# A change to a kernel

A Trainium2 kernel in raw Bass. Each change is traced through the code before it is run; then its result is given, and at the end why.

## The inputs

From the reference program:

~~~python
kernel_name = 'mk_gnn_resnorm_d2_gnn_r16_17e3e7'
~~~

The reference program's inputs, by name, type and shape:

~~~text
x: float32 [1250, 512]
src: int32 [21250]
dst: int32 [21250]
edge_attr_64: float32 [21250, 64]
L0_gnn_t0: float32 [1]
L0_gnn_mw1_0: float32 [512, 1024]
L0_gnn_mb1_0: float32 [1024]
L0_gnn_mlg_0: float32 [1024]
L0_gnn_mlb_0: float32 [1024]
L0_gnn_mw2_0: float32 [1024, 512]
L0_gnn_mb2_0: float32 [512]
L0_gnn_t1: float32 [1]
L0_gnn_mw1_1: float32 [512, 1024]
L0_gnn_mb1_1: float32 [1024]
L0_gnn_mlg_1: float32 [1024]
L0_gnn_mlb_1: float32 [1024]
L0_gnn_mw2_1: float32 [1024, 512]
L0_gnn_mb2_1: float32 [512]
L0_gnn_t2: float32 [1]
L0_gnn_mw1_2: float32 [512, 1024]
L0_gnn_mb1_2: float32 [1024]
L0_gnn_mlg_2: float32 [1024]
L0_gnn_mlb_2: float32 [1024]
L0_gnn_mw2_2: float32 [1024, 512]
L0_gnn_mb2_2: float32 [512]
L0_gnn_lng_1: float32 [512]
L0_gnn_lnb_1: float32 [512]
L0_gnn_lng_2: float32 [512]
L0_gnn_lnb_2: float32 [512]
L0_gnn_cw: float32 [1536, 512]
L0_gnn_cb: float32 [512]
L1_gnn_W1: float32 [1088, 512]
L1_gnn_b1: float32 [512]
L1_gnn_W2: float32 [512, 512]
L1_gnn_b2: float32 [512]
L1_gnn_W3: float32 [1024, 512]
L1_gnn_b3: float32 [512]
L1_gnn_W4: float32 [512, 512]
L1_gnn_b4: float32 [512]
L1_gnn_gamma: float32 [512]
L1_gnn_beta: float32 [512]
~~~

## The kernel

This version passes the check below. Parts that the changes do not touch are left out, as marked.

~~~python
import concourse.bass as bass
from concourse import mybir
from contextlib import ExitStack
F32 = mybir.dt.float32
F32R = mybir.dt.float32r
BF16 = mybir.dt.bfloat16
F16 = mybir.dt.float16
I32 = mybir.dt.int32
ALU = mybir.AluOpType
ACT = mybir.ActivationFunctionType
AX = mybir.AxisListType
P = 128
N, H, E, ED = 1250, 512, 21250, 64
NT = (N + P - 1) // P
NP = NT * P
LAST = N - (NT - 1) * P
KC = H // P
H2 = 2 * H
K2 = H2 // P
EP, EJ = 125, E // 125
# ... lines 21 to 23 left out
ROWS = TILES * P
ROW = ED + 4
# ... lines 26 to 32 left out
def carry(eng, S):
    eng.sem_inc(S("carried"), 1)
def r32(ap):
    return ap.bitcast(F32)
CREDIT, DMA_CREDIT = 2, 32
CREDITED_1 = ("onehots pair_counted pair_added h_hi h_lo u_psum u_added parts1 stat1 log1 rstd1 normed g_turned g_relu g_hi g_lo "
              "x_psum x_added parts2 stat2 log2 rstd2 x_normed x_scaled x_shifted x_out").split()
CREDITED_DMA_1 = "old_in0 old_in1 x_stored0 x_stored1".split()
# ... lines 41 to 49 stand in the diff
    return 16 * n + DMA_CREDIT
class Sems:
    def __init__(self, nc, half):
        self.nc, self.half, self.made = nc, half, {}
    def __call__(self, name):
        if name not in self.made:
            self.made[name] = self.nc.alloc_semaphore(name=f"{name}.{self.half}")
        return self.made[name]
    def give_credit(self, eng, compute, dma):
        for name in compute:
            eng.sem_inc(self(name), CREDIT)
        for name in dma:
            eng.sem_inc(self(name), DMA_CREDIT)
# ... lines 63 to 65 left out
def sort_edges(nc, S, K, T, A):
    with ExitStack() as c:
        sb = lambda n, s, d=F32: c.enter_context(nc.sbuf_tensor(n, s, d))
# ... lines 69 to 71 left out
        oh, cum = sb("oh", [EP, NT, EJ]), sb("cum", [EP, NT, EJ])
# ... lines 73 to 86 left out
        with nc.Block() as block:
            @block.sync
            def _(sp):
# ... lines 90 to 94 left out
                sp.dma_start(table_rows.rearrange("(p r) f -> p r f", p=P),
                             dum[:].unsqueeze(1).to_broadcast([P, ROWS // P, ROW])).then_inc(S("table_filled"), 16)
                sp.dma_start(T["x"][0][0:N, :], A["x"]).then_inc(S("x_padded"), 16)
                sp.wait_ge(S("zero_set"), 1)
                sp.dma_start(T["x"][0][N:NP, :], K["zeros"][0:NP - N, :]).then_inc(S("x_padded"), 16)
# ... lines 100 to 102 left out
            def _(pool):
                g = nc.gpsimd
                g.memset(K["ident"][:], 0.0).then_inc(S("ident_0"), 1)
# ... lines 106 to 190 left out
def count_edges(nc, S, K, T):
    with ExitStack() as c:
        sb = lambda n, s, d=F32: c.enter_context(nc.sbuf_tensor(n, s, d))
        oh_src = [sb(f"oh_src{u}", [P, 2, NP], BF16) for u in range(2)]
        oh_dst = [sb(f"oh_dst{u}", [P, 2, P], BF16) for u in range(2)]
        ps = [c.enter_context(nc.psum_tensor(f"pcount{u}", [P, 3 * 512], F32)) for u in range(2)]
        meta, counts = K["meta"], K["counts"]
        PART = TILES // 4
        with nc.Block() as block:
# ... lines 200 to 204 left out
            def pair(eng, q, u):
                v = nc.vector
                eng.wait_ge(S("pair_counted"), at(q - 1))
                for k in range(2):
                    v.tensor_scalar(oh_dst[u][:, k, :], K["iota"][:], meta[:, bass.ds(2 * q + k, 1), 2], None, ALU.is_equal)
                    last = v.tensor_scalar(oh_src[u][:, k, :], K["iota_n"][:], meta[:, bass.ds(2 * q + k, 1), 0], None, ALU.is_equal)
                last.then_inc(S("onehots"), 1)
            def add(eng, q, u):
# ... lines 213 to 232 left out
            def _(pe):
                with pe.Fori(0, PAIRS // 2) as it:
                    for u in range(2):
# ... lines 236 to 238 left out
                        for k in range(2):
                            for j in range(NT):
                                last = nc.tensor.matmul(ps[u][:, j * P:(j + 1) * P], oh_src[u][:, k, j * P:(j + 1) * P],
# ... lines 242 to 244 left out
def split_chunks(nc, S, c, tag, jobs, before=0):
    st = [c.enter_context(nc.sbuf_tensor(f"{tag}_stage{u}_{before}", [P, 1024], F32)) for u in range(2)]
# ... lines 247 to 249 left out
    def load(eng):
        for k, (src, hi, lo) in enumerate(jobs):
            if k >= 2:
                eng.wait_ge(S(f"{tag}_lo"), before + k - 1)
            eng.dma_start(view(k), src).then_inc(S(f"{tag}_in{k % 2}"), 16)
    def high(eng):
        for k, (src, hi, lo) in enumerate(jobs):
            eng.wait_ge(S(f"{tag}_in{k % 2}"), 16 * (before // 2 + k // 2 + 1))
            nc.scalar.copy(hi, view(k)).then_inc(S(f"{tag}_hi"), 1)
    def low(eng, alu, ks=None):
        for k in ks or range(len(jobs)):
            src, hi, lo = jobs[k]
            eng.wait_ge(S(f"{tag}_hi"), before + k + 1)
            alu.tensor_tensor(lo, view(k), r32(hi), ALU.subtract).then_inc(S(f"{tag}_lo"), 1)
# ... lines 264 to 266 left out
def aggregate(nc, S, K, T, A, W, l):
    with ExitStack() as c:
        sb = lambda n, s, d=F32: c.enter_context(nc.sbuf_tensor(f"{n}_{l}", s, d))
# ... lines 270 to 275 left out
        psd, psn, psx = ([c.enter_context(nc.psum_tensor(f"{n}{u}_{l}", [P, 512], F32)) for u in range(2)] for n in ("psd", "psn", "psx"))
# ... lines 277 to 279 left out
        load, high, low = split_chunks(nc, S, c, "w1", [
# ... lines 281 to 283 left out
        with nc.Block() as block:
# ... lines 285 to 317 left out
                v.tensor_scalar(dg[:], K["ident"][:], top[:], None, ALU.mult).then_inc(n("dg_set"), 1)
# ... lines 319 to 378 left out
            def _(pe):
# ... lines 380 to 390 left out
                for k in range(KC):
# ... lines 392 to 395 left out
                    for b, (c0, w) in enumerate(NB):
# ... lines 397 to 399 left out
                        for jj in range(w // P):
                            last = t.matmul(psx[u][:, jj * P:(jj + 1) * P], xc[k % 2][:, c0 // P + jj, :], K["ident"][:],
# ... lines 402 to 404 left out
                        for ps, his, los in ((psd, eh, el), (psn, mh, ml)):
                            for j in range(NT):
                                t.matmul(ps[u][:, 0:w], his[k % 2][:, j, :], K["counts"][:, j, c0:c0 + w], start=j == 0, stop=False)
                                last = t.matmul(ps[u][:, 0:w], los[k % 2][:, j, :], K["counts"][:, j, c0:c0 + w], start=False, stop=j == NT - 1)
                        last.then_inc(n("bank_ready"), 1)
def three(t, ps, hi, lo, wh, wl, n, lhs):
    for k in range(n):
        t.matmul(ps, lhs(hi, k), wh(k), start=k == 0, stop=False)
        t.matmul(ps, lhs(hi, k), wl(k), start=False, stop=False)
        last = t.matmul(ps, lhs(lo, k), wh(k), start=False, stop=k == n - 1)
    return last
def turn_tile(t, ps, x, n, ident):
    for k in range(n):
        last = t.matmul(ps[:, k * P:(k + 1) * P], x[:, k * P:(k + 1) * P], ident, is_transpose=True,
                        start=k % 4 == 0, stop=k % 4 == 3 or k == n - 1, skip_group_check=True)
    return last
def mean_var(nc, eng, x, n, st, mv, S, i, stat, own):
    v = nc.vector
    for h in range(n):
        last = v.bn_stats(st[:, 6 * h:6 * h + 6], x[:, h * 512:(h + 1) * 512])
# ... lines 425 to 428 left out
def rstd(nc, eng, K, mv, S, i, stat, log, done):
    eng.wait_ge(S(stat), at(i + 1))
    nc.scalar.activation(mv[:, 1:2], mv[:, 1:2], ACT.Ln, bias=K["ln_eps"][:]).then_inc(S(log), 1)
    eng.wait_ge(S(log), at(i + 1))
    nc.scalar.activation(mv[:, 1:2], mv[:, 1:2], ACT.Exp, scale=-0.5).then_inc(S(done), 1)
def feed_forward(nc, S, K, T, A, W, l):
    with ExitStack() as c:
        sb = lambda n, s, d=F32: c.enter_context(nc.sbuf_tensor(f"{n}_f{l}", s, d))
# ... lines 437 to 447 left out
        psu = [c.enter_context(nc.psum_tensor(f"psu{u}_f{l}", [P, H2], F32)) for u in range(2)]
        psg = c.enter_context(nc.psum_tensor(f"psg_f{l}", [P, H2], F32))
        psx = [c.enter_context(nc.psum_tensor(f"psx{u}_f{l}", [P, H], F32)) for u in range(2)]
        w2 = rows(A[f"L0_gnn_mw2_{l}"], K2)
        load, high, low = split_chunks(nc, S, c, "w2", [
# ... lines 453 to 457 left out
        with nc.Block() as block:
# ... lines 459 to 473 left out
            def _(act):
# ... lines 475 to 479 left out
                def norm1(i, u):
                    rstd(nc, act, K, mv1[u], S, B + i, "stat1", "log1", "rstd1")
                def relu_g(i, u):
# ... lines 483 to 485 left out
                    for k in range(K2):
                        last = s.activation(gr[:, k * P:(k + 1) * P], psg[:, k * P:(k + 1) * P], ACT.Relu,
# ... lines 488 to 492 left out
                def norm2(i, u):
                    if l:
                        rstd(nc, act, K, mv2[u], S, BR + i, "stat2", "log2", "rstd2")
# ... lines 496 to 532 left out
            def _(dve):
                v = nc.vector
                def first(i, u):
                    dve.wait_ge(S("u_psum"), at(B + i + 1))
                    dve.wait_ge(S("normed"), at(B + i))
                    v.tensor_tensor(uu[:], psu[u][:], W["b1"][:], ALU.add).then_inc(S("u_added"), 1)
                    dve.wait_ge(S("u_added"), at(B + i + 1))
                    dve.wait_ge(S("stat1"), at(B + i))
                    mean_var(nc, dve, uu, 2, st1, mv1[u][:], S, B + i, "stat1", "parts1")
                    dve.wait_ge(S("rstd1"), at(B + i + 1))
                    dve.wait_ge(S("g_turned"), at(B + i - 1))
                    v.tensor_scalar(gg[u][:], uu[:], mv1[u][:, 0:1], mv1[u][:, 1:2], ALU.subtract, ALU.mult).then_inc(S("normed"), 1)
                def second(i, u, half):
                    dve.wait_ge(S("x_psum"), at(B + i + 1))
                    dve.wait_ge(S("x_out"), at(B + i))
                    dve.wait_ge(S(f"x_stored{u}"), dma_at(B // 2 + half))
                    if l == 0:
                        v.tensor_tensor(xn[u][:], psx[u][:], W["b2"][:], ALU.add).then_inc(S("x_out"), 1)
                        return
                    q = BR + i
                    v.tensor_tensor(xr[:], psx[u][:], W["b2"][:], ALU.add).then_inc(S("x_added"), 1)
                    dve.wait_ge(S("x_added"), at(q + 1))
                    dve.wait_ge(S("stat2"), at(q))
                    mean_var(nc, dve, xr, 1, st2, mv2[u][:], S, q, "stat2", "parts2")
                    dve.wait_ge(S("rstd2"), at(q + 1))
                    v.tensor_scalar(xr[:], xr[:], mv2[u][:, 0:1], mv2[u][:, 1:2], ALU.subtract, ALU.mult).then_inc(S("x_normed"), 1)
                    dve.wait_ge(S("x_normed"), at(q + 1))
                    v.tensor_tensor(xr[:], xr[:], W["g2"][:], ALU.mult).then_inc(S("x_scaled"), 1)
                    dve.wait_ge(S("x_scaled"), at(q + 1))
                    v.tensor_tensor(xr[:], xr[:], W["a2"][:], ALU.add).then_inc(S("x_shifted"), 1)
                    dve.wait_ge(S("x_shifted"), at(q + 1))
                    dve.wait_ge(S(f"old_in{u}"), dma_at(BR // 2 + half + 1))
                    v.scalar_tensor_tensor(xn[u][:], xr[:], 0.0, old[u][:], ALU.max, ALU.add).then_inc(S("x_out"), 1)
# ... lines 566 to 575 left out
            def _(pe):
                t = nc.tensor
                def up(i, u):
                    pe.wait_ge(S("h_lo"), at(B + i + 1))
                    pe.wait_ge(S("u_added"), at(B + i - 1))
                    for h in range(2):
                        last = three(t, psu[u][:, h * 512:(h + 1) * 512], hh[u], hl[u],
                                     lambda k: W["w1h"][:, k, h * 512:(h + 1) * 512],
                                     lambda k: W["w1l"][:, k, h * 512:(h + 1) * 512], KC, lambda a, k: a[:, k, :])
                    last.then_inc(S("u_psum"), 1)
                def down(i, u):
                    pe.wait_ge(S("normed"), at(B + i + 1))
                    pe.wait_ge(S("g_relu"), at(B + i))
                    turn_tile(t, psg, gg[u], K2, K["ident"][:]).then_inc(S("g_turned"), 1)
                    pe.wait_ge(S("g_lo"), at(B + i + 1))
                    pe.wait_ge(S("x_out"), at(B + i - 1))
                    three(t, psx[u][:], gh, gl, lambda k: w2h[:, k, :], lambda k: w2l[:, k, :], K2,
                          lambda a, k: a[:, k * P:(k + 1) * P]).then_inc(S("x_psum"), 1)
                up(0, 0)
                pe.wait_ge(S("w2_lo"), KC * (l + 1))
                with pe.Fori(0, NT // 2 - 1) as it:
                    for u in range(2):
                        up(2 * it + u + 1, 1 - u)
                        down(2 * it + u, u)
# ... lines 600 to 613 stand in the diff
        pt, qt = sb("pt", [P, H]), sb("qt", [P, H])
        cb, b1 = sb("cb", [P, H]), sb("b1", [P, H])
        psc = c.enter_context(nc.psum_tensor("psc_j", [P, 3 * H], F32))
        psy = c.enter_context(nc.psum_tensor("psy_j", [P, H], F32))
        psn = c.enter_context(nc.psum_tensor("psn_j", [P, H], F32))
        psp = c.enter_context(nc.psum_tensor("psp_j", [P, H], F32))
        psq = c.enter_context(nc.psum_tensor("psq_j", [P, H], F32))
        cw, w1 = rows(A["L0_gnn_cw"], CC), rows(A["L1_gnn_W1"][0:H2, :], K2)
        load, high, low = split_chunks(nc, S, c, "join", [
            (cw[:, 2 * k:2 * k + 2, :], cwh[:, 2 * k:2 * k + 2, :], cwl[:, 2 * k:2 * k + 2, :]) for k in range(CC // 2)] + [
# ... lines 624 to 659 stand in the diff
                    act.wait_ge(S("p_out"), at(i + 1))
# ... lines 661 to 690 stand in the diff
                    dve.wait_ge(S("y_rstd"), at(i + 1))
                    dve.wait_ge(S("n_turned"), at(i))
                    dve.wait_ge(S("x_kept"), at(i))
                    v.tensor_scalar(xt[:], yy[:], mv[:, 0:1], mv[:, 1:2], ALU.subtract, ALU.mult).then_inc(S("y_norm"), 1)
# ... lines 695 to 716 stand in the diff
                    pool.wait_ge(S("y_norm"), at(i + 1))
                    carry(pool, S)
                    nc.gpsimd.tensor_copy(W["X"][:, bass.ds(i, 1), :], xt[:]).then_inc(S("x_kept"), 1)
# ... lines 720 to 733 stand in the diff
                    pe.wait_ge(S("n_lo"), at(i))
                    turn_tile(t, psn, xt, KC, K["ident"][:]).then_inc(S("n_turned"), 1)
                def parts(i):
                    pe.wait_ge(S("n_lo"), at(i + 1))
                    pe.wait_ge(S("p_out"), at(i))
                    pe.wait_ge(S("q_out"), at(i))
                    three(t, psp[:], nh, nl, lambda k: abh[:, k, :], lambda k: abl[:, k, :], KC,
# ... lines 741 to 756 stand in the diff
    with ExitStack() as c:
        sb = lambda n, s, d=F32: c.enter_context(nc.sbuf_tensor(f"{n}_e", s, d))
        w2h, w2l = sb("w2h", [P, KC, H], F32R), sb("w2l", [P, KC, H], F32R)
        wc = sb("wc", [ED, H])
        wch2 = sb("wch2", [P, H], F32R)
        wcl = sb("wcl", [ED, H], F32R)
        at_rows = [sb(f"at_rows{u}", [P, 4, P]) for u in range(2)]
        attr = sb("attr", [P, 4 * P], F32R)
        G = [sb(f"G{u}", [P, 4, H]) for u in range(2)]
        GI = [sb(f"GI{u}", [P, 4, 2], I32) for u in range(2)]
        zw = [sb(f"zw{u}", [P, H2]) for u in range(2)]
        zh = [sb(f"zh{u}", [P, H2]) for u in range(2)]
        hh, hl = ([sb(f"{n}{u}", [P, KC, 512], F32R) for u in range(2)] for n in ("hh", "hl"))
        mw = [sb(f"mw{u}", [P, H2]) for u in range(2)]
        mx = [sb(f"mx{u}", [P, H2]) for u in range(2)]
        hot = [sb(f"hot{u}", [P, 4, P]) for u in range(2)]
        b2 = sb("b2", [P, H])
        psa = c.enter_context(nc.psum_tensor("psa_e", [P, 512], F32))
        psz = [c.enter_context(nc.psum_tensor(f"psz{u}_e", [P, H2], F32)) for u in range(2)]
        psm = c.enter_context(nc.psum_tensor("psm_e", [P, H2], F32))
        pss = c.enter_context(nc.psum_tensor("pss_e", [P, H], F32))
        w2 = rows(A["L1_gnn_W2"], KC)
        load, high, low = split_chunks(nc, S, c, "edge", [
            (w2[:, 2 * k:2 * k + 2, :], w2h[:, 2 * k:2 * k + 2, :], w2l[:, 2 * k:2 * k + 2, :]) for k in range(2)])
        table = T["table"].rearrange("(t p) f -> p t f", p=P)
        with nc.Block() as block:
            @block.sync
            def _(sp):
                sp.dma_start(wc[:], A["L1_gnn_W1"][H2:H2 + ED, :]).then_inc(S("wc_in"), 16)
                sp.dma_start(b2[:], A["L1_gnn_b2"].partition_broadcast(P)).then_inc(S("edge_b2_in"), 16)
                load(sp)
                with sp.Fori(0, QUADS // 2) as it:
                    for u in range(2):
                        q = 2 * it + u
                        sp.wait_ge(S("attr_turned"), at(q - 1))
                        sp.dma_start(at_rows[u][:, :, 0:ED], table[:, bass.ds(4 * q, 4), 0:ED]).then_inc(S(f"attr_in{u}"), 16)
# ... lines 793 to 801 left out
            def _(pool):
                g = nc.gpsimd
                def index(q, u):
                    pool.wait_ge(S("z_ready"), at(2 * q - 2))
                    carry(pool, S)
                    g.tensor_copy(GI[u][:], K["src_dst"][:, bass.ds(4 * q, 4), :]).then_inc(S("index_copied"), 1)
                    pool.wait_ge(S("index_copied"), at(q + 1))
                    carry(pool, S)
                    for k in range(4):
                        g.indirect_dma_start(out=G[u][:, k, :], out_offset=None, in_=T["src_part"],
                                             in_offset=bass.IndirectOffsetOnAxis(ap=GI[u][:, k, 0:1], axis=0)).then_inc(S(f"src_rows{u}"), 16)
# ... lines 813 to 841 left out
            def _(pe):
                t = nc.tensor
                def turn_attr(q, u, it):
                    pe.wait_ge(S(f"attr_in{u}"), dma_at(it + 1))
                    pe.wait_ge(S("attr_lo"), at(q))
                    for k in range(4):
                        last = t.matmul(psa[:, k * P:(k + 1) * P], at_rows[u][:, k, :], K["ident"][:], is_transpose=True,
                                        start=k == 0, stop=k == 3, skip_group_check=True)
                    last.then_inc(S("attr_turned"), 1)
                def layer1(q, u, it):
                    pe.wait_ge(S(f"dst_rows{u}"), 64 * it + 64)
                    for f in range(2):
# ... lines 854 to 861 left out
                        for a in range(2):
# ... lines 863 to 865 left out
                            last = t.matmul(out, wcl[:, j * P:(j + 1) * P], attr[0:ED, :], start=False, stop=True, skip_group_check=True)
                        last.then_inc(S("z_ready"), 1)
                def layer2(q, u, f):
# ... lines 869 to 872 left out
                    for a in range(2):
                        e0 = (2 * f + a) * P
                        last = three(t, psm[:, a * 512:(a + 1) * 512], hh[u], hl[u], lambda k: w2h[:, k, :], lambda k: w2l[:, k, :],
# ... lines 876 to 889 left out
                def body(q, u, it, back, attrs, more):
                    if more:
                        layer1(q + 1, 1 - u, it + u)
                    if back:
                        sum_up(q - 1, 1 - u, 0)
                    layer2(q, u, 0)
                    if back:
                        sum_up(q - 1, 1 - u, 1)
                    if attrs:
                        turn_attr(q + 2, u, it + 1)
                    layer2(q, u, 1)
# ... lines 901 to 905 left out
            def _(act):
# ... lines 907 to 953 left out
                def body(q, u, it, back, attrs, more):
                    if back:
                        m_exp(q - 1, 1)
                    if more:
                        z_exp(q + 1, 0)
                        z_exp(q + 1, 1)
                    if back:
                        m_r(q - 1, 1)
                    if more:
                        z_r(q + 1, 0)
                        z_r(q + 1, 1)
                        z_hi(q + 1, 1 - u, 0)
                        z_hi(q + 1, 1 - u, 1)
                    m_exp(q, 0)
                    if attrs:
                        attr_high(q + 2)
                    m_r(q, 0)
# ... lines 971 to 974 left out
            def _(dve):
# ... lines 976 to 999 left out
                def m_msg(q, f):
                    n = 2 * q + f
                    dve.wait_ge(S("m_r"), at(n + 1))
                    v.scalar_tensor_tensor(mw[f][:], mw[f][:], 1.0, mx[f][:], ALU.subtract, ALU.mult).then_inc(S("m_msg"), 1)
                def attr_low(q):
                    dve.wait_ge(S("attr_hi"), at(q + 1))
                    v.tensor_tensor(attr[ED:P, :], psa[0:ED, :], r32(attr[0:ED, :]), ALU.subtract).then_inc(S("attr_lo"), 1)
                def onehots(q, u):
                    dve.wait_ge(S("seg_ready"), at(2 * q - 2))
                    for k in range(4):
                        last = v.tensor_scalar(hot[u][:, k, :], K["iota"][:], K["meta"][:, bass.ds(4 * q + k, 1), 2], None, ALU.is_equal)
                    last.then_inc(S("onehot"), 1)
                def add_sums(q, f):
# ... lines 1013 to 1015 left out
                    agg = W["agg"][:, bass.ds(tile, 1), :]
                    dve.wait_ge(S("seg_added"), at(n))
                    v.tensor_tensor(agg, agg, pss[:], ALU.add).then_inc(S("seg_added"), 1)
# ... lines 1019 to 1023 left out
                v.memset(W["agg"][:], 0.0).then_inc(S("agg_zero"), 1)
                dve.wait_ge(S("agg_zero"), 1)
                dve.wait_ge(S("wc_split"), 1)
                v.tensor_tensor(wcl[:], wc[:], r32(wch2[0:ED, :]), ALU.subtract).then_inc(S("wc_split"), 1)
# ... lines 1028 to 1032 left out
                def body(q, u, it, back, attrs, more):
                    if back:
                        m_u(q - 1, 1)
                    if more:
                        z_u(q + 1, 0)
                        z_u(q + 1, 1)
                    if back:
                        m_msg(q - 1, 1)
                        add_sums(q - 1, 0)
                    if more:
                        z_h(q + 1, 0)
                        z_h(q + 1, 1)
                    m_x(q, 0)
                    if back:
                        add_sums(q - 1, 1)
                    onehots(q, u)
                    m_u(q, 0)
                    if attrs:
                        attr_low(q + 2)
                    m_msg(q, 0)
                    m_x(q, 1)
                both(dve, body)
                m_u(QUADS - 1, 1)
                m_msg(QUADS - 1, 1)
                add_sums(QUADS - 1, 0)
                add_sums(QUADS - 1, 1)
def update_nodes(nc, S, K, T, A, W, out):
    with ExitStack() as c:
        sb = lambda n, s, d=F32: c.enter_context(nc.sbuf_tensor(f"{n}_u", s, d))
# ... lines 1062 to 1068 stand in the diff
        ft = [sb(f"ft{u}", [P, H]) for u in range(2)]
        st, mv = sb("st", [P, 6]), sb("mv", [P, 2])
# ... lines 1071 to 1093 stand in the diff
                load(sp)
                for tile, name in ((b3, "b3"), (b4, "b4"), (ga, "gamma"), (be, "beta")):
                    sp.dma_start(tile[:], A[f"L1_gnn_{name}"].partition_broadcast(P)).then_inc(S("upd_rows"), 16)
                whole = out[0:(NT - 1) * P, :].rearrange("(j p) d -> p j d", p=P)
                def store(i, u):
                    sp.wait_ge(S("f_out"), at(i + 1))
                    sp.dma_start(whole[:, bass.ds(i, 1), :], ft[u][:]).then_inc(S(f"f_stored{u}"), 16)
                with sp.Fori(0, NT // 2 - 1) as it:
                    for u in range(2):
                        store(2 * it + u, u)
                store(NT - 2, 0)
                sp.wait_ge(S("f_out"), at(NT))
                sp.dma_start(out[(NT - 1) * P:N, :], ft[1][0:LAST, :]).then_inc(S("f_stored1"), 16)
                for u in range(2):
                    sp.wait_ge(S(f"f_stored{u}"), dma_at(NT // 2))
            @block.gpsimd
# ... lines 1110 to 1211 stand in the diff
        S = Sems(nc, 1)
        sb = lambda n, s, d=F32: ctx.enter_context(nc.sbuf_tensor(n, s, d))
        dram = lambda n, s: nc.dram_tensor(n, s, F32, kind="Internal").ap()
        K = {"ident": sb("ident", [P, P]), "ones": sb("ones", [P, P]), "zeros": sb("zeros", [P, H]),
             "iota": sb("iota", [P, P]), "iota_n": sb("iota_n", [P, NP], F16), "ln_eps": sb("ln_eps", [P, 1]),
             "pair_tile": sb("pair_tile", [P, PAIRS], I32), "meta": sb("meta", [P, TILES, 4]),
             "src_dst": sb("src_dst", [P, TILES, 2], I32)}
        T = {"table": dram("table", (ROWS, ROW)), "x": [dram(f"x{l}", (NP, H)) for l in range(4)],
             "src_part": dram("src_part", (NP, H)), "dst_part": dram("dst_part", (NP, H))}
        with ExitStack() as first:
            s0 = lambda n, s, d=F32: first.enter_context(nc.sbuf_tensor(n, s, d))
            K["counts"] = s0("counts", [P, NT, NP], F32R)
            sort_edges(nc, S, K, T, A)
            count_edges(nc, S, K, T)
            W = {"hT": s0("hT", [P, KC, NP]), "w1h": s0("w1h", [P, KC, H2], F32R), "w1l": s0("w1l", [P, KC, H2], F32R),
                 "b1": s0("b1", [P, H2]), "b2": s0("b2", [P, H]), "g1": s0("g1", [P, K2]), "a1": s0("a1", [P, K2]),
                 "g2": s0("g2", [P, H]), "a2": s0("a2", [P, H])}
            for l in range(3):
                aggregate(nc, S, K, T, A, W, l)
                feed_forward(nc, S, K, T, A, W, l)
        S.close()
        S = Sems(nc, 2)
        W = {"X": sb("X", [P, NT, H]), "agg": sb("agg", [P, NT, H])}
# ... lines 1235 to 1251 left out
~~~

## The check

Each version is built for the chip and then run in the instruction-level simulator with its race detector on. The run must end, and the outputs must be finite and agree with the reference within bounds. A version can fail by a data race, a semaphore race, a deadlock, NaN or inf, wrong values, a read of memory that it has not written, or a refusal by the build. The simulator fills memory that was never written with NaN and refuses most reads of bytes that still belong to an earlier tile.

## Change 1, to the kernel above

~~~diff
--- before.py
+++ after.py
@@ -41,9 +41,9 @@
 CREDITED_2 = ("cat_turned cat_hi cat_lo y_psum y_biased y_added y_parts y_stat y_log y_rstd y_norm x_kept n_turned n_hi n_lo pq_psum p_out q_out "
               "index_copied attr_turned attr_hi attr_lo z_ready z_exp z_min z_u z_ln z_r z_h z_hi z_lo "
               "m_ready m_x m_exp m_min m_u m_ln m_r m_msg onehot seg_ready seg_added "
-              "o_kept o_agg o_turned o_hi o_lo v_psum v_x v_exp v_min v_u v_ln v_r v_out v_turned v_hi v_lo w_psum "
-              "f_base f_y f_parts1 f_stat1 f_log1 f_rstd1 f_norm1 f_scaled f_shifted f_sum f_parts2 f_stat2 f_log2 f_rstd2 f_out").split()
-CREDITED_DMA_2 = "cat_in p_stored q_stored attr_in0 attr_in1 f_stored0 f_stored1".split()
+              "o_kept o_turned o_hi o_lo v_psum v_x v_exp v_min v_u v_ln v_r v_out v_turned v_hi v_lo w_psum "
+              "f_y f_parts1 f_stat1 f_log1 f_rstd1 f_scaled f_sum f_parts2 f_stat2 f_log2 f_rstd2 f_out").split()
+CREDITED_DMA_2 = "cat_in0 cat_in1 p_stored q_stored attr_in0 attr_in1 f_stored0 f_stored1".split()
 def at(n):
     return n + CREDIT
 def dma_at(n):
@@ -600,14 +600,24 @@
                 up(NT - 1, 1)
                 down(NT - 2, 0)
                 down(NT - 1, 1)
+def pipeline(eng, lo, hi, last, body):
+    def straight(s):
+        body(s, lambda o: (s + o) % 2, lambda o: (s + o) // 2, lambda o: 0 <= s + o < NT)
+    for s in range(-1, lo):
+        straight(s)
+    with eng.Fori(0, (hi - lo) // 2) as it:
+        for k in range(2):
+            body(lo + k + 2 * it, lambda o: (lo + k + o) % 2, lambda o: it + (lo + k + o) // 2, lambda o: True)
+    for s in range(hi, last + 1):
+        straight(s)
 def join_layers(nc, S, K, T, A, W):
     with ExitStack() as c:
         sb = lambda n, s, d=F32: c.enter_context(nc.sbuf_tensor(f"{n}_j", s, d))
         CC = 3 * KC
         cwh, cwl = sb("cwh", [P, CC, H], F32R), sb("cwl", [P, CC, H], F32R)
         abh, abl = sb("abh", [P, K2, H], F32R), sb("abl", [P, K2, H], F32R)
-        cat = sb("cat", [P, 4, H])
-        ch, cl = sb("ch", [P, 3 * H], F32R), sb("cl", [P, 3 * H], F32R)
+        cat = [sb(f"cat{u}", [P, 4, H]) for u in range(2)]
+        ch, cl = ([sb(f"{n}{u}", [P, 3 * H], F32R) for u in range(2)] for n in ("ch", "cl"))
         nh, nl = sb("nh", [P, H], F32R), sb("nl", [P, H], F32R)
         yy, xt = sb("yy", [P, H]), sb("xt", [P, H])
         st, mv = sb("st", [P, 6]), sb("mv", [P, 2])
@@ -624,36 +634,37 @@
             (w1[:, 2 * k:2 * k + 2, :], abh[:, 2 * k:2 * k + 2, :], abl[:, 2 * k:2 * k + 2, :]) for k in range(KC)])
         CHUNKS = CC // 2 + KC
         tiles = lambda x: x.rearrange("(j p) d -> p j d", p=P)
+        steps = lambda eng, body: pipeline(eng, 1, NT - 1, NT, body)
         with nc.Block() as block:
             @block.sync
             def _(sp):
-                def bring(i):
-                    sp.wait_ge(S("cat_turned"), at(i))
-                    sp.wait_ge(S("y_added"), at(i))
+                def bring(i, u):
+                    sp.wait_ge(S("cat_turned"), at(i - 1))
+                    sp.wait_ge(S("y_added"), at(i - 1))
                     for l in range(4):
-                        sp.dma_start(cat[:, l, :], tiles(T["x"][l])[:, bass.ds(i, 1), :]).then_inc(S("cat_in"), 16)
+                        sp.dma_start(cat[u][:, l, :], tiles(T["x"][l])[:, bass.ds(i, 1), :]).then_inc(S(f"cat_in{u}"), 16)
                 S.give_credit(sp, CREDITED_2, CREDITED_DMA_2)
-                bring(0)
+                for u in range(2):
+                    bring(u, u)
                 load(sp)
                 sp.dma_start(cb[:], A["L0_gnn_cb"].partition_broadcast(P)).then_inc(S("join_rows"), 16)
                 sp.dma_start(b1[:], A["L1_gnn_b1"].partition_broadcast(P)).then_inc(S("join_rows"), 16)
-                with sp.Fori(1, NT) as i:
-                    bring(i)
+                with sp.Fori(1, NT // 2) as it:
+                    for u in range(2):
+                        bring(2 * it + u, u)
             @block.scalar
             def _(act):
                 s = nc.scalar
                 s.preload_act_table_set(EXP_AND_LOG)
-                def cat_high(i):
+                def cat_high(i, u):
                     act.wait_ge(S("cat_turned"), at(i + 1))
-                    act.wait_ge(S("y_psum"), at(i))
-                    s.copy(ch[:], psc[:]).then_inc(S("cat_hi"), 1)
-                def norm(i):
-                    rstd(nc, act, K, mv, S, i, "y_stat", "y_log", "y_rstd")
+                    act.wait_ge(S("y_psum"), at(i - 1))
+                    s.copy(ch[u][:], psc[:]).then_inc(S("cat_hi"), 1)
                 def x_high(i):
                     act.wait_ge(S("n_turned"), at(i + 1))
                     act.wait_ge(S("pq_psum"), at(i))
                     s.copy(nh[:], psn[:]).then_inc(S("n_hi"), 1)
-                def store_p(i):
+                def store(i):
                     act.wait_ge(S("pq_psum"), at(i + 1))
                     act.wait_ge(S("p_stored"), dma_at(i))
                     s.copy(pt[:], psp[:]).then_inc(S("p_out"), 1)
@@ -661,30 +672,33 @@
                     act.dma_start(tiles(T["src_part"])[:, bass.ds(i, 1), :], pt[:]).then_inc(S("p_stored"), 16)
                     act.wait_ge(S("q_out"), at(i + 1))
                     act.dma_start(tiles(T["dst_part"])[:, bass.ds(i, 1), :], qt[:]).then_inc(S("q_stored"), 16)
-                high(act)
-                cat_high(0)
-                norm(0)
-                with act.Fori(1, NT) as i:
-                    cat_high(i)
-                    x_high(i - 1)
-                    norm(i)
-                    store_p(i - 1)
-                x_high(NT - 1)
-                store_p(NT - 1)
+                def body(s, par, half, has):
+                    if has(1):
+                        cat_high(s + 1, par(1))
+                        if not has(0):
+                            high(act)
+                    if has(-1):
+                        x_high(s - 1)
+                    if has(0):
+                        rstd(nc, act, K, mv, S, s, "y_stat", "y_log", "y_rstd")
+                    if has(-1):
+                        store(s - 1)
+                steps(act, body)
                 act.wait_ge(S("p_stored"), dma_at(NT))
                 act.wait_ge(S("q_stored"), dma_at(NT))
             @block.vector
             def _(dve):
                 v = nc.vector
-                def cat_low(i):
+                def cat_low(i, u):
                     dve.wait_ge(S("cat_hi"), at(i + 1))
-                    v.tensor_tensor(cl[:], psc[:], r32(ch[:]), ALU.subtract).then_inc(S("cat_lo"), 1)
-                def norm(i):
+                    v.tensor_tensor(cl[u][:], psc[:], r32(ch[u][:]), ALU.subtract).then_inc(S("cat_lo"), 1)
+                def norm(i, u, half):
+                    dve.wait_ge(S(f"cat_in{u}"), dma_at(4 * half + 4))
                     dve.wait_ge(S("y_psum"), at(i + 1))
                     dve.wait_ge(S("y_norm"), at(i))
                     v.tensor_tensor(yy[:], psy[:], cb[:], ALU.add).then_inc(S("y_biased"), 1)
                     dve.wait_ge(S("y_biased"), at(i + 1))
-                    v.tensor_tensor(yy[:], yy[:], cat[:, 0, :], ALU.add).then_inc(S("y_added"), 1)
+                    v.tensor_tensor(yy[:], yy[:], cat[u][:, 0, :], ALU.add).then_inc(S("y_added"), 1)
                     dve.wait_ge(S("y_added"), at(i + 1))
                     dve.wait_ge(S("y_stat"), at(i))
                     mean_var(nc, dve, yy, 1, st, mv[:], S, i, "y_stat", "y_parts")
@@ -695,22 +709,23 @@
                 def x_low(i):
                     dve.wait_ge(S("n_hi"), at(i + 1))
                     v.tensor_tensor(nl[:], psn[:], r32(nh[:]), ALU.subtract).then_inc(S("n_lo"), 1)
-                def store_q(i):
+                def dst_part(i):
                     dve.wait_ge(S("pq_psum"), at(i + 1))
                     dve.wait_ge(S("q_stored"), dma_at(i))
                     v.tensor_tensor(qt[:], psq[:], b1[:], ALU.add).then_inc(S("q_out"), 1)
-                low(dve, v)
+                def body(s, par, half, has):
+                    if has(1):
+                        cat_low(s + 1, par(1))
+                        if not has(0):
+                            low(dve, v)
+                    if has(-1):
+                        x_low(s - 1)
+                    if has(0):
+                        norm(s, par(0), half(0))
+                    if has(-1):
+                        dst_part(s - 1)
                 dve.wait_ge(S("join_rows"), 32)
-                cat_low(0)
-                dve.wait_ge(S("cat_in"), dma_at(4))
-                norm(0)
-                with dve.Fori(1, NT) as i:
-                    cat_low(i)
-                    x_low(i - 1)
-                    norm(i)
-                    store_q(i - 1)
-                x_low(NT - 1)
-                store_q(NT - 1)
+                steps(dve, body)
             @block.gpsimd
             def _(pool):
                 with pool.Fori(0, NT) as i:
@@ -720,14 +735,14 @@
             @block.tensor
             def _(pe):
                 t = nc.tensor
-                def turn_cat(i):
-                    pe.wait_ge(S("cat_in"), dma_at(4 * i + 4))
+                def turn_cat(i, u, half):
+                    pe.wait_ge(S(f"cat_in{u}"), dma_at(4 * half + 4))
                     pe.wait_ge(S("cat_lo"), at(i))
-                    turn_tile(t, psc, cat[:, 1:4, :].rearrange("p l d -> p (l d)"), CC, K["ident"][:]).then_inc(S("cat_turned"), 1)
-                def product(i):
+                    turn_tile(t, psc, cat[u][:, 1:4, :].rearrange("p l d -> p (l d)"), CC, K["ident"][:]).then_inc(S("cat_turned"), 1)
+                def product(i, u):
                     pe.wait_ge(S("cat_lo"), at(i + 1))
                     pe.wait_ge(S("y_biased"), at(i))
-                    three(t, psy[:], ch, cl, lambda k: cwh[:, k, :], lambda k: cwl[:, k, :], CC,
+                    three(t, psy[:], ch[u], cl[u], lambda k: cwh[:, k, :], lambda k: cwl[:, k, :], CC,
                           lambda a, k: a[:, k * P:(k + 1) * P]).then_inc(S("y_psum"), 1)
                 def turn_x(i):
                     pe.wait_ge(S("y_norm"), at(i + 1))
@@ -741,16 +756,20 @@
                           lambda a, k: a[:, k * P:(k + 1) * P])
                     three(t, psq[:], nh, nl, lambda k: abh[:, KC + k, :], lambda k: abl[:, KC + k, :], KC,
                           lambda a, k: a[:, k * P:(k + 1) * P]).then_inc(S("pq_psum"), 1)
-                pe.wait_ge(S("join_lo"), CHUNKS)
-                turn_cat(0)
-                product(0)
-                with pe.Fori(1, NT) as i:
-                    turn_cat(i)
-                    turn_x(i - 1)
-                    product(i)
-                    parts(i - 1)
-                turn_x(NT - 1)
-                parts(NT - 1)
+                def body(s, par, half, has):
+                    if has(1):
+                        turn_cat(s + 1, par(1), half(1))
+                    if has(-1):
+                        turn_x(s - 1)
+                    if has(0):
+                        if not has(-1):
+                            pe.wait_ge(S("join_lo"), CC // 2)
+                        product(s, par(0))
+                        if not has(-1):
+                            pe.wait_ge(S("join_lo"), CHUNKS)
+                    if has(-1):
+                        parts(s - 1)
+                steps(pe, body)
 def mish_square(v, w):
     return v.scalar_tensor_tensor(w, w, 2.0, w, ALU.add, ALU.mult)
 def edge_messages(nc, S, K, T, A, W):
@@ -1062,7 +1081,8 @@
         w3h, w3l = sb("w3h", [P, K2, H], F32R), sb("w3l", [P, K2, H], F32R)
         w4h, w4l = sb("w4h", [P, KC, H], F32R), sb("w4l", [P, KC, H], F32R)
         xa = [sb(f"xa{u}", [P, H2]) for u in range(2)]
-        oh, ol = sb("oh", [P, H2], F32R), sb("ol", [P, H2], F32R)
+        xb, xe = sb("xb", [P, NT, H]), sb("xe", [P, NT, H])
+        oh, ol = ([sb(f"{n}{u}", [P, H2], F32R) for u in range(2)] for n in ("oh", "ol"))
         vx, vw, vo = sb("vx", [P, H]), sb("vw", [P, H]), sb("vo", [P, H])
         vh, vl = sb("vh", [P, H], F32R), sb("vl", [P, H], F32R)
         yy = sb("yy", [P, H])
@@ -1071,23 +1091,14 @@
         sf, mf = sb("sf", [P, 6]), sb("mf", [P, 2])
         b3, b4, ga, be = (sb(n, [P, H]) for n in ("b3", "b4", "ga", "be"))
         pso = c.enter_context(nc.psum_tensor("pso_u", [P, H2], F32))
-        psv = c.enter_context(nc.psum_tensor("psv_u", [P, H], F32))
+        psv = [c.enter_context(nc.psum_tensor(f"psv{u}_u", [P, H], F32)) for u in range(2)]
         pst = c.enter_context(nc.psum_tensor("pst_u", [P, H], F32))
         psw = c.enter_context(nc.psum_tensor("psw_u", [P, H], F32))
         w3, w4 = rows(A["L1_gnn_W3"], K2), rows(A["L1_gnn_W4"], KC)
         load, high, low = split_chunks(nc, S, c, "upd", [
             (w3[:, 2 * k:2 * k + 2, :], w3h[:, 2 * k:2 * k + 2, :], w3l[:, 2 * k:2 * k + 2, :]) for k in range(KC)] + [
             (w4[:, 2 * k:2 * k + 2, :], w4h[:, 2 * k:2 * k + 2, :], w4l[:, 2 * k:2 * k + 2, :]) for k in range(2)])
-        def skewed(eng, first, second):
-            first(0, 0)
-            with eng.Fori(0, NT // 2 - 1) as it:
-                first(2 * it + 1, 1)
-                second(2 * it, 0, it)
-                first(2 * it + 2, 0)
-                second(2 * it + 1, 1, it)
-            first(NT - 1, 1)
-            second(NT - 2, 0, NT // 2 - 1)
-            second(NT - 1, 1, NT // 2 - 1)
+        steps = lambda eng, body: pipeline(eng, 3, NT - 1, NT + 2, body)
         with nc.Block() as block:
             @block.sync
             def _(sp):
@@ -1110,102 +1121,154 @@
             def _(pool):
                 g = nc.gpsimd
                 def keep(i, u):
-                    pool.wait_ge(S("f_sum"), at(i - 1))
+                    pool.wait_ge(S("o_turned"), at(i - 1))
                     carry(pool, S)
                     g.tensor_copy(xa[u][:, 0:H], W["X"][:, bass.ds(i, 1), :]).then_inc(S("o_kept"), 1)
-                    g.tensor_copy(xa[u][:, H:H2], W["agg"][:, bass.ds(i, 1), :]).then_inc(S("o_agg"), 1)
-                with pool.Fori(0, NT // 2) as it:
+                    g.tensor_copy(xa[u][:, H:H2], W["agg"][:, bass.ds(i, 1), :]).then_inc(S("o_kept"), 1)
+                for u in range(2):
+                    keep(u, u)
+                pool.wait_ge(S("upd_rows"), 64)
+                g.tensor_tensor(xb[:], W["X"][:], b4[:].unsqueeze(1).to_broadcast([P, NT, H]), ALU.add).then_inc(S("bases"), 1)
+                g.tensor_tensor(xe[:], W["X"][:], be[:].unsqueeze(1).to_broadcast([P, NT, H]), ALU.add).then_inc(S("bases"), 1)
+                with pool.Fori(1, NT // 2) as it:
                     for u in range(2):
                         keep(2 * it + u, u)
             @block.tensor
             def _(pe):
                 t = nc.tensor
-                def first(i, u):
-                    pe.wait_ge(S("o_agg"), at(i + 1))
+                def turn_xa(i, u):
+                    pe.wait_ge(S("o_kept"), at(2 * i + 2))
                     pe.wait_ge(S("o_lo"), at(i))
                     turn_tile(t, pso, xa[u], K2, K["ident"][:]).then_inc(S("o_turned"), 1)
+                def product3(i, u):
                     pe.wait_ge(S("o_lo"), at(i + 1))
-                    pe.wait_ge(S("v_x"), at(i))
-                    three(t, psv[:], oh, ol, lambda k: w3h[:, k, :], lambda k: w3l[:, k, :], K2,
+                    pe.wait_ge(S("v_x"), at(i - 1))
+                    three(t, psv[u][:], oh[u], ol[u], lambda k: w3h[:, k, :], lambda k: w3l[:, k, :], K2,
                           lambda a, k: a[:, k * P:(k + 1) * P]).then_inc(S("v_psum"), 1)
-                def second(i, u, half):
+                def turn_u(i):
                     pe.wait_ge(S("v_out"), at(i + 1))
                     pe.wait_ge(S("v_lo"), at(i))
                     turn_tile(t, pst, vo, KC, K["ident"][:]).then_inc(S("v_turned"), 1)
+                def product4(i):
                     pe.wait_ge(S("v_lo"), at(i + 1))
                     pe.wait_ge(S("f_y"), at(i))
                     three(t, psw[:], vh, vl, lambda k: w4h[:, k, :], lambda k: w4l[:, k, :], KC,
                           lambda a, k: a[:, k * P:(k + 1) * P]).then_inc(S("w_psum"), 1)
-                pe.wait_ge(S("upd_lo"), KC + 2)
-                skewed(pe, first, second)
+                def body(s, par, half, has):
+                    if has(1):
+                        turn_xa(s + 1, par(1))
+                    if has(-2):
+                        turn_u(s - 2)
+                    if has(0):
+                        if not has(-1):
+                            pe.wait_ge(S("upd_lo"), KC)
+                        product3(s, par(0))
+                        if not has(-1):
+                            pe.wait_ge(S("upd_lo"), KC + 2)
+                    if has(-2):
+                        product4(s - 2)
+                steps(pe, body)
             @block.scalar
             def _(act):
                 s = nc.scalar
                 s.preload_act_table_set(EXP_AND_LOG)
-                def first(i, u):
+                def xa_high(i, u):
                     act.wait_ge(S("o_turned"), at(i + 1))
-                    act.wait_ge(S("v_psum"), at(i))
-                    s.copy(oh[:, 0:H], pso[:, 0:H])
-                    s.mul(oh[:, H:H2], pso[:, H:H2], -1.0).then_inc(S("o_hi"), 1)
+                    act.wait_ge(S("v_psum"), at(i - 1))
+                    s.copy(oh[u][:, 0:H], pso[:, 0:H])
+                    s.mul(oh[u][:, H:H2], pso[:, H:H2], -1.0).then_inc(S("o_hi"), 1)
+                def mish_exp(i):
                     act.wait_ge(S("v_x"), at(i + 1))
                     act.wait_ge(S("v_out"), at(i))
                     s.activation(vw[:], vx[:], ACT.Exp).then_inc(S("v_exp"), 1)
+                def mish_r(i):
                     act.wait_ge(S("v_u"), at(i + 1))
                     s.activation(vw[:], vw[:], ACT.Ln, scale=0.5, bias=1.0).then_inc(S("v_ln"), 1)
                     act.wait_ge(S("v_ln"), at(i + 1))
                     s.activation(vw[:], vw[:], ACT.Exp, scale=-1.0).then_inc(S("v_r"), 1)
-                def second(i, u, half):
+                def u_high(i):
                     act.wait_ge(S("v_turned"), at(i + 1))
                     act.wait_ge(S("w_psum"), at(i))
                     s.copy(vh[:], pst[:]).then_inc(S("v_hi"), 1)
-                    rstd(nc, act, K, mv, S, i, "f_stat1", "f_log1", "f_rstd1")
-                    rstd(nc, act, K, mf, S, i, "f_stat2", "f_log2", "f_rstd2")
-                high(act)
-                skewed(act, first, second)
+                def body(s, par, half, has):
+                    if has(-1):
+                        mish_exp(s - 1)
+                    if has(-3):
+                        rstd(nc, act, K, mv, S, s - 3, "f_stat1", "f_log1", "f_rstd1")
+                    if has(1):
+                        xa_high(s + 1, par(1))
+                        if not has(0):
+                            high(act)
+                    if has(-1):
+                        mish_r(s - 1)
+                    if has(-2):
+                        u_high(s - 2)
+                    if has(-3):
+                        rstd(nc, act, K, mf, S, s - 3, "f_stat2", "f_log2", "f_rstd2")
+                steps(act, body)
             @block.vector
             def _(dve):
                 v = nc.vector
-                def first(i, u):
+                def xa_low(i, u):
                     dve.wait_ge(S("o_hi"), at(i + 1))
-                    v.tensor_tensor(ol[:, 0:H], pso[:, 0:H], r32(oh[:, 0:H]), ALU.subtract)
-                    v.scalar_tensor_tensor(ol[:, H:H2], pso[:, H:H2], -1.0, r32(oh[:, H:H2]), ALU.mult, ALU.subtract).then_inc(S("o_lo"), 1)
+                    v.tensor_tensor(ol[u][:, 0:H], pso[:, 0:H], r32(oh[u][:, 0:H]), ALU.subtract)
+                    v.scalar_tensor_tensor(ol[u][:, H:H2], pso[:, H:H2], -1.0, r32(oh[u][:, H:H2]), ALU.mult, ALU.subtract).then_inc(S("o_lo"), 1)
+                def mish_x(i, u):
                     dve.wait_ge(S("v_psum"), at(i + 1))
                     dve.wait_ge(S("v_out"), at(i))
-                    v.tensor_tensor(vx[:], psv[:], b3[:], ALU.add).then_inc(S("v_x"), 1)
+                    v.tensor_tensor(vx[:], psv[u][:], b3[:], ALU.add).then_inc(S("v_x"), 1)
+                def mish_u(i):
                     dve.wait_ge(S("v_exp"), at(i + 1))
                     v.tensor_scalar(vw[:], vw[:], CAP, None, ALU.min).then_inc(S("v_min"), 1)
                     dve.wait_ge(S("v_min"), at(i + 1))
                     mish_square(v, vw[:]).then_inc(S("v_u"), 1)
+                def mish_out(i):
                     dve.wait_ge(S("v_r"), at(i + 1))
                     dve.wait_ge(S("v_turned"), at(i))
                     v.scalar_tensor_tensor(vo[:], vw[:], 1.0, vx[:], ALU.subtract, ALU.mult).then_inc(S("v_out"), 1)
-                def second(i, u, half):
+                def u_low(i):
                     dve.wait_ge(S("v_hi"), at(i + 1))
                     v.tensor_tensor(vl[:], pst[:], r32(vh[:]), ALU.subtract).then_inc(S("v_lo"), 1)
+                def add_x(i):
+                    dve.wait_ge(S("w_psum"), at(i + 1))
                     dve.wait_ge(S("f_sum"), at(i))
                     dve.wait_ge(S("f_out"), at(i))
-                    v.tensor_tensor(yy[:], xa[u][:, 0:H], b4[:], ALU.add).then_inc(S("f_base"), 1)
-                    dve.wait_ge(S("w_psum"), at(i + 1))
-                    dve.wait_ge(S("f_base"), at(i + 1))
-                    v.tensor_tensor(yy[:], yy[:], psw[:], ALU.subtract).then_inc(S("f_y"), 1)
+                    v.tensor_tensor(yy[:].unsqueeze(1), xb[:, bass.ds(i, 1), :], psw[:].unsqueeze(1), ALU.subtract).then_inc(S("f_y"), 1)
                     dve.wait_ge(S("f_y"), at(i + 1))
                     mean_var(nc, dve, yy, 1, st, mv[:], S, i, "f_stat1", "f_parts1")
+                def norm1(i):
                     dve.wait_ge(S("f_rstd1"), at(i + 1))
-                    v.tensor_scalar(yy[:], yy[:], mv[:, 0:1], mv[:, 1:2], ALU.subtract, ALU.mult).then_inc(S("f_norm1"), 1)
-                    dve.wait_ge(S("f_norm1"), at(i + 1))
-                    v.tensor_tensor(yy[:], yy[:], ga[:], ALU.mult).then_inc(S("f_scaled"), 1)
+                    v.scalar_tensor_tensor(yy[:], yy[:], mv[:, 0:1], ga[:], ALU.subtract, ALU.mult).then_inc(S("f_scaled"), 1)
                     dve.wait_ge(S("f_scaled"), at(i + 1))
-                    v.tensor_tensor(yy[:], yy[:], be[:], ALU.add).then_inc(S("f_shifted"), 1)
-                    dve.wait_ge(S("f_shifted"), at(i + 1))
-                    v.tensor_tensor(yy[:], yy[:], xa[u][:, 0:H], ALU.add).then_inc(S("f_sum"), 1)
+                    v.scalar_tensor_tensor(yy[:].unsqueeze(1), yy[:].unsqueeze(1), mv[:, 1:2], xe[:, bass.ds(i, 1), :], ALU.mult, ALU.add).then_inc(S("f_sum"), 1)
                     dve.wait_ge(S("f_sum"), at(i + 1))
                     mean_var(nc, dve, yy, 1, sf, mf[:], S, i, "f_stat2", "f_parts2")
+                def norm2(i, u, half):
                     dve.wait_ge(S("f_rstd2"), at(i + 1))
                     dve.wait_ge(S(f"f_stored{u}"), dma_at(half))
                     v.tensor_scalar(ft[u][:], yy[:], mf[:, 0:1], mf[:, 1:2], ALU.subtract, ALU.mult).then_inc(S("f_out"), 1)
-                low(dve, v)
+                def body(s, par, half, has):
+                    if has(-1):
+                        mish_x(s - 1, par(-1))
+                    if has(-3):
+                        add_x(s - 3)
+                    if has(-1):
+                        mish_u(s - 1)
+                    if has(1):
+                        xa_low(s + 1, par(1))
+                        if not has(0):
+                            low(dve, v)
+                    if has(-3):
+                        norm1(s - 3)
+                    if has(-1):
+                        mish_out(s - 1)
+                    if has(-2):
+                        u_low(s - 2)
+                    if has(-3):
+                        norm2(s - 3, par(-3), half(-3))
                 dve.wait_ge(S("upd_rows"), 64)
-                skewed(dve, first, second)
+                dve.wait_ge(S("bases"), 2)
+                steps(dve, body)
 def program(nc, A, out):
     ctx = ExitStack()
     with ctx:
~~~

### Trace

1. The diff, hunk by hunk.
- Credit lists: `o_agg`, `f_base`, `f_norm1`, `f_shifted` go; `cat_in` becomes `cat_in0`, `cat_in1`.
- New `pipeline(eng, lo, hi, last, body)`: straight steps, a `Fori` of two steps per trip, straight steps.
- `join_layers` buffers: `cat`, `ch`, `cl` doubled.
- Join SP: `bring(i, u)` with waits one tile looser, two tiles brought before `load(sp)`, loop from 1 to NT // 2.
- Join ACT: `high(act)` moves inside `body`, after `cat_high(0)`.
- Join DVE: `low(dve, v)` moves inside `body`, after `cat_low(0)`; `norm` waits on `cat_in{u}`; the `join_rows` wait stands just before `steps(dve, body)`.
- Join PE: `join_lo` awaited in two parts, 6 and `CHUNKS`.
- `update_nodes`: new `xb`, `xe`; `oh`, `ol`, `psv` doubled; `skewed` goes; Pool builds `xb`, `xe` under semaphore `bases`; PE, ACT, DVE get a `body` run by `steps`; DVE waits `upd_rows` and `bases` before its steps.

2. Credit lists. CREDIT is 2, DMA_CREDIT 32. `cat_in0` and `cat_in1` are used through `dma_at(4 * half + 4)`, which is 96 for half 0: 32 of credit plus four DMAs of 16. `bases` has no credit and is awaited at a raw 2, with two increments. `o_kept` now gets two increments per tile and is awaited at `at(2 * i + 2)`: tile 0 needs 4, credit 2 plus 2. The counts agree.

3. `pipeline` by hand. NT = 10. Join: lo 1, hi 9, last 10, so straight s = -1, 0; four trips covering s = 1..8; straight s = 9, 10. At s = 1 tiles 2, 1, 0 are touched; at s = 8 tiles 9, 8, 7; at s = 10 only tile 9. Update: lo 3, hi 9, last 12, so straight -1..2, three trips covering 3..8, straight 9..12. At s = 3, tile s - 3 is 0; at s = 8, tile s + 1 is 9; at s = 12, tile 9 has its last stage. With lo + k + o = 4 + 1, half is `it + 2`, tile 5 + 2 * it, which agrees. Each tile gets each stage once.

4. Space in update. `w3h`, `w3l` 32768, `w4h`, `w4l` 16384, `xa` 8192, `xb`, `xe` 40960, `oh`, `ol` 16384, `vx`, `vw`, `vo` 6144, `vh`, `vl` 4096, `yy` 2048, `ft` 4096, four rows 8192, stages 8192: 147456 bytes. `W` adds 40960, giving 188416. The visible constants add about 6 KiB plus tables of 24 bytes per tile and 4 per pair, near 11 KB in all for roughly 176 tiles. About 199 KB stands against the 208 KiB that the Trainium skill's SBUF page calls usable. Join comes to the same 147456 plus `W`. PSUM: join 3 + 4 = 7 banks, update 2 + 2 + 1 + 1 = 6, of eight.

5. Does the second `cat` slot get overwritten early? `bring(2, 0)` waits `cat_turned` at 3, so tile 0 is turned, and `y_added` at 3, so `norm(0)` has read `cat[0][:, 0, :]`. Those are the two readers. The PE wait for tile 0's 96 on `cat_in0` precedes that turn, so increments of tile 2 cannot help meet it. Closed.

6. Does `ch[u]`, `cl[u]` reuse hold? `cat_high(2, 0)` waits `y_psum` at `at(1)` = 3, product 0 finished. `cat_low(2, 0)` waits `cat_hi` of tile 2, after that. PSUM `psc` is rewritten by `turn_cat(1)` only past `cat_lo` at 3, and that subtraction follows the ACT copy through `cat_hi`. Closed.

7. Start of the join block, engine by engine, since `low` moved. SP runs `give_credit`, `bring(0, 0)`, `bring(1, 1)`, then `load(sp)`, and only after it the lines
`sp.dma_start(cb[:], ...).then_inc(S("join_rows"), 16)` and `sp.dma_start(b1[:], ...).then_inc(S("join_rows"), 16)`.
Inside `load`, for k >= 2: `eng.wait_ge(S(f"{tag}_lo"), before + k - 1)`. Here the tag is `join`, `before` is the default 0, and there are 6 + 4 = 10 jobs. Jobs 0 and 1 are issued; job 2 waits for `join_lo` >= 1.

8. Who raises `join_lo`? Only `low`: `.then_inc(S(f"{tag}_lo"), 1)`, called by `low(dve, v)`. The name is in no credit list. In the old code the DVE order was `low(dve, v)`, then `dve.wait_ge(S("join_rows"), 32)`. In the new code the order is
`dve.wait_ge(S("join_rows"), 32)`
`steps(dve, body)`
with `low(dve, v)` inside `body` at s = -1. The first DVE instruction of the block that these lines give is therefore a wait for 32.

9. Can `join_rows` reach 32 without `low`? Its two increments of 16 are issued by SP after the whole of `load(sp)`. SP stands at job 2 with `join_lo` at 0. DVE stands at `join_rows` at 0. No other engine raises either: ACT's `high` raises `join_hi`, PE raises neither and itself stops when `turn_cat(1)` waits for `cat_lo` at 3 with the value at 2. The name `join_rows` is not credited. SP waits for DVE and DVE waits for SP: a cycle on every schedule.

10. Does DMA asynchrony break the cycle? The semaphore wait sits on the issuing sequencer, as the Trainium skill's DMA page says, so later DMAs of SP are not issued while it waits. The cycle stays.

11. The update block, briefly. SP runs `load(sp)` before the four `upd_rows` DMAs, with `upd_lo` again raised only by `low`. DVE begins with `dve.wait_ge(S("upd_rows"), 64)` and `dve.wait_ge(S("bases"), 2)`, with `low` again inside `body`. The same cycle would close there, and `bases` depends on `upd_rows` through Pool's own wait as well.

12. Anything that fails sooner? Before the stall the join issues eight `cat` DMAs, two chunk loads, `turn_cat(0)`, `cat_high(0)` and splitting copies. `turn_cat(0)` waits for 96 on `cat_in0`; ACT waits `cat_turned`; chunk highs wait `join_in0`, `join_in1` at 16. Each of these is ordered. The earlier phases are unchanged apart from no credited name they use.

13. Forecast: the reordered waits make SP and DVE wait on each other at the start of `join_layers`, certain on every schedule and met before any arithmetic of the new pipeline matters. A hang is expected.

Verdict before the run: it deadlocks (chance of passing: 2 in 100).

### Result

The version deadlocked.

~~~text
DeadlockException: Deadlock detected!
simulate(): machine quiescent with 37 timeline(s) still parked — deadlock:
  core 0 I-5281: parked on SemWait { wait: SyncWait { sync_type: semaphore, id: 180, ant_name: Some("join_lo.2"), wait_mode: sem_ge_imm, wait_value: Some(1), wait_reg: None }, receive_overhead_ns: 0 }
  core 0 I-5342: parked on SemWait { wait: SyncWait { sync_type: semaphore, id: 178, ant_name: Some("join_in0.2"), wait_mode: sem_ge_imm, wait_value: Some(32), wait_reg: None }, receive_overhead_ns: 8 }
  core 0 I-5464: parked on SemWait { wait: SyncWait { sync_type: semaphore, id: 181, ant_name: Some("join_rows.2"), wait_mode: sem_ge_imm, wait_value: Some(32), wait_reg: None }, receive_overhead_ns: 11 }
  core 0 I-5631: parked on SemWait { wait: SyncWait { sync_type: semaphore, id: 110, ant_name: Some("y_norm.2"), wait_mode: sem_ge_reg, wait_value: None, wait_reg: Some("Pool_tmp_5628") }, receive_overhead_ns: 8 }
[cut]
~~~

## Trying a fix

Steps 7 to 9 found it: SP is parked on `join_lo.2` >= 1, DVE on `join_rows.2` >= 32; `join_in0.2` at 32 is chunk job 2, never issued. The waits must follow `low` and precede first use. Step 11's update cycle gets the same cure.

~~~diff
--- before.py
+++ after.py
@@ -719,4 +719,5 @@
                         if not has(0):
                             low(dve, v)
+                            dve.wait_ge(S("join_rows"), 32)
                     if has(-1):
                         x_low(s - 1)
@@ -725,5 +726,4 @@
                     if has(-1):
                         dst_part(s - 1)
-                dve.wait_ge(S("join_rows"), 32)
                 steps(dve, body)
             @block.gpsimd
@@ -1259,4 +1259,6 @@
                         if not has(0):
                             low(dve, v)
+                            dve.wait_ge(S("upd_rows"), 64)
+                            dve.wait_ge(S("bases"), 2)
                     if has(-3):
                         norm1(s - 3)
@@ -1267,6 +1269,4 @@
                     if has(-3):
                         norm2(s - 3, par(-3), half(-3))
-                dve.wait_ge(S("upd_rows"), 64)
-                dve.wait_ge(S("bases"), 2)
                 steps(dve, body)
 def program(nc, A, out):
~~~

At s = -1 `low` now runs first, so SP finishes `load` and issues the row DMAs; Pool then builds `bases`. The first readers, `norm(0)`, `mish_x(0)` and `add_x(0)`, come in later steps. No count or buffer changes. The remaining risk lies in the update's new pipeline, hidden so far: its order was walked without finding a cycle, but a race in a left-out part could still show. Chance of passing: 85 in 100.

The patched version passed the check.

The run confirms that both blocks finish with these waits behind `low`; the patched version was not run on a chip. The patch cures the fault and gives up none of the change. The update hunks were not tested alone, so they are not proven needed by a run. "The waits must follow `low`" is too strong: issuing the row loads ahead of `load(sp)` would also break each cycle.

## Why change 1 failed

Each engine passes its own waits in program order, so a wait whose increments lie behind another engine's wait on this engine's later work can never be met. The order comes from the code; the Trainium skill's DMA page adds that a DMA's wait is taken on the issuing sequencer. Before the change, DVE ran `low(dve, v)` ahead of the `join_rows` wait. A chip would hang as well (not run).

The trace in hindsight. The forecast was right. Steps 7 to 9 decided it, and they hold. Recounted: 6 + 4 = 10 join jobs, 147456 bytes in each block without the small statistics tiles (`st`, `mv` and, in the update, `sf`, `mf`), which step 4 leaves out and which add under 100 bytes, seven and six PSUM banks, `cat_lo` at 2 against 3. The verdict rested on no left-out line. Step 4's table size used a rough tile count, with ample room. The passing run settles the doubts in steps 2 to 6 for the simulator: counts, space and slot reuse hold there. The second cycle, in step 11, follows from the code; its stall was never run, since the first one came before it and the patched version removes both.

To carry over. When a chunk-splitting helper is moved later on a consumer engine, list the waits now ahead of it, and check that the increments they need do not depend, directly or through another engine, on that helper's work.
